# Transformer layer: normalised projections, local attention and top-eight mixture of experts

A Trainium2 kernel in raw Bass, and a series of changes to it. Each change is traced through the code, then its result is given.

`project` walks 4096 tokens in eight chunks of 512: the vector engine normalises a chunk into a three-slot `rows` ring, the tensor engine transposes it through PSUM and multiplies it with the weights, and the scalar engine copies the products out. `project` also picks eight experts per token, which `route` and `experts` run through rings of weight and token buffers. `attend` handles sixteen groups of four heads in eight steps each, with scores, exponentials and value products spread over the tensor, scalar and vector engines and two PSUM banks collecting the outputs. `merge` projects the heads and stores the result. Counted semaphores order the engines: a consumer waits for its producer's count, and a producer waits for the count that frees a slot or a bank.

## The inputs

The reference program's inputs, by name, type and shape:

~~~text
L0_attn_x: float32 [4, 1024, 256]
L0_attn_w_qkv: float32 [768, 256]
L0_attn_w_proj: float32 [256, 256]
L0_ffn_router_w: float32 [256, 64]
L0_ffn_shared_gate_w: float32 [256, 128]
L0_ffn_shared_up_w: float32 [256, 128]
L0_ffn_shared_down_w: float32 [128, 256]
L0_ffn_expert_gate_k: float32 [64, 256, 128]
L0_ffn_expert_up_k: float32 [64, 256, 128]
L0_ffn_expert_down_k: float32 [64, 128, 256]
~~~

## The kernel

This version passes the check below. Parts that the changes do not touch are left out, as marked.

~~~python
from contextlib import ExitStack
from itertools import count
import numpy as np
import concourse.bass as bass
from concourse import mybir
F32 = mybir.dt.float32
BF16 = mybir.dt.bfloat16
F16 = mybir.dt.float16
I32 = mybir.dt.int32
ALU = mybir.AluOpType
ACT = mybir.ActivationFunctionType
AX = mybir.AxisListType
P = 128
B, T, D = 4, 1024, 256
NTOK = B * T
NTILE = NTOK // P
NH, DK = 16, 16
TT = T // P
NE, K, I = 64, 8, 128
EPS = 1e-5
MAGIC = float(0x5F3759DF)
NEG = -1.0e30
CH = 512
NCH = NTOK // CH
TPC = CH // P
NSPLIT = 3
NQK, NROWS = 3, 3
Q_RUNS, K_RUNS = ((0, 3, 0), (3, 2, 1), (5, 1, 2)), ((0, 3, 0), (3, 2, 0), (5, 1, 0))
KS = 6 * DK
KM = KS + 2
NU = B * NH
HG = 4
NG = NU // HG
NQ = 2
GPB = NG // B
NB_ROUTED = (NTOK * K) // P + NE
W_COL = D
ROW = D + NE
WCOLS = 2 * 2 * I + D
XR = 16
WR = 16
WARM = 8
YR = 4
MB = 3
HIGH = NTOK // 2 - 1
MINE = float(1 << 20)
IOTA = 6 * P + 2 * MB
VALUE = IOTA + NB_ROUTED
NCONST = VALUE + NTILE
LAG = 2
CUT = TT // 2 + 1
PARTS = (0, CUT), (CUT, TT)
PACK, PACK_BITS = 4, 6
WORD = (1 << (PACK * PACK_BITS)) - 1
NUMBER = count()
class Chain:
    def __init__(self, engine, semaphore, base=0):
        self.engine, self.semaphore, self.base, self.n = engine, semaphore, base, 0
    def done(self, instruction):
        instruction.then_inc(self.semaphore, 1)
        self.n += 1
    def wait(self):
        self.engine.wait_ge(self.semaphore, self.base + self.n)
def project(nc, ctx, x, w_qk, w_vr, w_exp, c_f32, keep):
    q_d, k_d, rows_d = keep["q_d"], keep["k_d"], keep["rows_d"]
# ... lines 66 to 68 left out
    def sb(name, shape, dt=F32):
        return ctx.enter_context(nc.sbuf_tensor(name, shape, dt))
    def sem(name):
        return ctx.enter_context(nc.semaphore(name))
    parts = keep["wb"][:, 0:WARM * WCOLS].bitcast(BF16).rearrange("p (j o n t) -> p j o n t", j=2, o=4, n=NSPLIT)
    rows = sb("rows", [P, NROWS, TPC, ROW])
    wqk = sb("wqk", [P, 2, 2 * D])
    wvr = sb("wvr", [P, 2, D + NE])
# ... lines 77 to 83 left out
    best = sb("best", [P, TPC, K])
    rsum = sb("rsum", [P, 2, 2, TPC])
    XT, QK, VR, CNT = 0, 2, 5, 7
    totals = banks[CNT][:, TPC * NE:(TPC + 1) * NE]
    consts_in, weights_in = sem("consts_in"), sem("weights_in")
    x_in = [sem(f"x_in{c}") for c in range(NCH)]
    consts_ready = sem("consts_ready")
    dve_a, dve_b, dve_c = sem("dve_a"), sem("dve_b"), sem("dve_c")
    xn_ready, turned, xT_ready = sem("xn_ready"), sem("turned"), sem("xT_ready")
    qk_ready, hi_ready, rest_ready, mid_ready, lo_ready = (
        sem("qk_ready"), sem("hi_ready"), sem("rest_ready"), sem("mid_ready"), sem("lo_ready"))
    parts_out, rows_out, w_sh, shared_in = keep["parts_out"], keep["rows_out"], keep["w_sh"], keep["shared_in"]
    vr_ready, vr_free, ex_ready, aff_ready = sem("vr_ready"), sem("vr_free"), sem("ex_ready"), sem("aff_ready")
    chosen_ready, share_ready, count_ready, count_read = (
        sem("chosen_ready"), sem("share_ready"), sem("count_ready"), sem("count_read"))
    weights_ready, rows_ready = sem("weights_ready"), sem("rows_ready")
    def reach(engine, semaphore, value):
        if value > 0:
            engine.wait_ge(semaphore, value)
    def store_part(queue, c, o):
        for k in range(2):
            at = c // 2 * (D // (HG * DK)) + (o % 2) * 2 + k
            mine = parts[k * HG * DK:(k + 1) * HG * DK, c % 2, o, :, :]
            for first, n, part in Q_RUNS if o < 2 else ((0, NSPLIT, 0),):
                src = mine[:, part:part + 1, :].to_broadcast([HG * DK, n, CH]) if o < 2 else mine
                queue.dma_start((q_d, k_d)[o // 2][at, c % 2, first:first + n, :, :, :]
                                .rearrange("n d h t -> (d h) n t"), src).then_inc(parts_out[c % 2], 16)
    def sync(sp):
        def load(c):
            sp.dma_start(res[:, c * TPC:(c + 1) * TPC, :], x[c * TPC:(c + 1) * TPC, :, :]
                         .rearrange("n p c -> p n c")).then_inc(x_in[c], 16)
        load(0)
        sp.dma_start(consts[:, :], c_f32).then_inc(consts_in, 16)
        sp.dma_start(wvr[:, :, :], w_vr).then_inc(weights_in, 16)
        sp.dma_start(wqk[:, :, :], w_qk).then_inc(weights_in, 16)
        for c in range(1, NCH):
            load(c)
        sp.dma_start(w_sh[:, :], w_exp[NE, :, :]).then_inc(shared_in, 16)
        for c in range(NCH):
            for o in range(2 if c == NCH - 1 else 4):
                sp.wait_ge(lo_ready, c * 4 + o + 1)
                store_part(sp, c, o)
            sp.wait_ge(rows_ready, c + 1)
            sp.dma_start(rows_d[c * CH:(c + 1) * CH, :].rearrange("(n p) c -> p n c", p=P),
                         rows[:, c % NROWS, :, :]).then_inc(rows_out[c % NROWS], 16)
    def scalar(act):
        def copy_xT(c):
            act.wait_ge(turned, c + 1)
            nc.scalar.copy(xT_all[:, :, c * CH:(c + 1) * CH], keep["psum"][:, XT:XT + 2, :]).then_inc(xT_ready, 1)
        def take_vr(c, t):
            act.wait_ge(vr_ready, c * TPC + t + 1)
            nc.scalar.copy(v_sb[:, c // 2 * NH:(c // 2 + 1) * NH, c % 2 * TPC + t, :],
                           banks[VR + t % 2][:, 0:D].rearrange("p (h d) -> p h d", h=NH))
            if t == 0:
                reach(act, aff_ready, c - 1)
            nc.scalar.activation(ex[:, c % 2, t, :], banks[VR + t % 2][:, D:D + NE], ACT.Exp, scale=-1.0
                                 ).then_inc(vr_free, 1)
        def add_one(c):
            act.wait_ge(vr_free, (c + 1) * TPC)
            nc.scalar.activation(ex[:, c % 2, :, :], ex[:, c % 2, :, :], ACT.Copy, bias=1.0).then_inc(ex_ready, 1)
        def take_hi(c, o):
            if o == 0:
                reach(act, parts_out[c % 2], c // 2 * (16 * 16))
            act.wait_ge(qk_ready, c * 4 + o + 1)
            nc.scalar.activation(parts[:, c % 2, o, 0, :], banks[QK + (c * 4 + o) % NQK][:, :], ACT.Copy,
                                 scale=0.25 if o < 2 else 1.0).then_inc(hi_ready, 1)
        def take_mid(c, o):
            act.wait_ge(rest_ready, c * 4 + o + 1)
            nc.scalar.copy(parts[:, c % 2, o, 1, :], rest[:, (c * 4 + o) % NQK, :]).then_inc(mid_ready, 1)
        copy_xT(0)
        for c in range(NCH):
            take_vr(c, 0)
            if c > 0:
                take_mid(c - 1, 3)
            for t in range(1, TPC):
                take_vr(c, t)
            add_one(c)
            take_hi(c, 0)
            take_mid(c, 0)
            take_hi(c, 1)
            if c + 1 < NCH:
                copy_xT(c + 1)
            take_mid(c, 1)
            take_hi(c, 2)
            take_mid(c, 2)
            take_hi(c, 3)
        take_mid(NCH - 1, 3)
        for o in (2, 3):
            act.wait_ge(lo_ready, (NCH - 1) * 4 + o + 1)
            store_part(act, NCH - 1, o)
    def gpsimd(pool):
        for c in range(NCH):
# ... lines 176 to 183 left out
            pool.wait_ge(weights_ready, c + 1)
            nc.gpsimd.tensor_tensor(rows[:, c % NROWS, :, W_COL:W_COL + NE], weights[:, :, :],
                                    rsum[:, c % 2, 1, :].unsqueeze(2).to_broadcast([P, TPC, NE]),
                                    ALU.mult).then_inc(rows_ready, 1)
    def vector(dve):
        var, cho = Chain(dve, dve_a), Chain(dve, dve_b)
        def columns(c):
            first = 0 if c == 0 else (c - 1) % 2 * TPC
            return first, slice(0, TPC if c in (0, NCH - 1) else 2 * TPC)
        def moments(c):
            dve.wait_ge(x_in[c], 16)
            for t in range(TPC):
                var.done(nc.vector.bn_stats(stats[:, columns(c)[0] + t, :], res[:, c * TPC + t, :]))
        def sums(c):
            _, w = columns(c)
            var.wait()
            var.done(nc.vector.tensor_tensor(small[:, 0, w], stats[:, w, 1], stats[:, w, 4], ALU.add))
            var.done(nc.vector.tensor_tensor(small[:, 1, w], stats[:, w, 1], stats[:, w, 4], ALU.subtract))
            var.done(nc.vector.tensor_tensor(small[:, 2, w], stats[:, w, 2], stats[:, w, 5], ALU.add))
        def means(c):
            _, w = columns(c)
            var.wait()
            var.done(nc.vector.tensor_scalar(small[:, 5, w], small[:, 0, w], 0.5, None, ALU.mult))
            var.done(nc.vector.tensor_tensor(small[:, 1, w], small[:, 1, w], small[:, 1, w], ALU.mult))
            var.done(nc.vector.tensor_scalar(small[:, 2, w], small[:, 2, w], 1.0 / D, EPS, ALU.mult, ALU.add))
# ... lines 209 to 223 left out
        ROOT = 6, 4, 6, 9
# ... lines 225 to 238 left out
        def roots(c):
            sums(c)
            means(c)
            variance(c)
            halve(c)
            guess(c)
            for n in range(3):
                square(c, n)
                error(c)
                better(c, n)
        def normalise(c):
            var.wait()
            reach(dve, rows_out[c % NROWS], c // NROWS * 16)
            reach(dve, turned, c - NROWS + 1)
            for t in range(TPC):
                at = columns(c)[0] + t
                done = nc.vector.tensor_scalar(rows[:, c % NROWS, t, 0:D], res[:, c * TPC + t, :],
                                               small[:, 5, at:at + 1], small[:, 9, at:at + 1],
                                               ALU.subtract, ALU.mult)
            done.then_inc(xn_ready, 1)
        def leave(c, o):
            n = c * 4 + o
            dve.wait_ge(hi_ready, n + 1)
            reach(dve, lo_ready, n - NQK + 1)
            nc.vector.scalar_tensor_tensor(rest[:, n % NQK, :], banks[QK + n % NQK][:, :], 0.25 if o < 2 else 1.0,
                                           parts[:, c % 2, o, 0, :], ALU.mult, ALU.subtract
                                           ).then_inc(rest_ready, 1)
        def affinities(c):
            dve.wait_ge(ex_ready, c + 1)
            reach(dve, rows_ready, c - 1)
            nc.vector.reciprocal(aff[:, c % 2, :, :], ex[:, c % 2, :, :]).then_inc(aff_ready, 1)
        def maxima(c):
# ... lines 271 to 277 left out
        def add_best(c):
            cho.done(nc.vector.tensor_reduce(rsum[:, c % 2, 0, :], best[:, :, :], AX.X, ALU.add))
        def choose(c):
            cho.wait()
            nc.vector.tensor_scalar(chosen[:, (c + 1) * TPC:(c + 2) * TPC, :], marked[:, :, :], 0.0, None,
                                    ALU.is_lt).then_inc(chosen_ready, 1)
            cho.done(nc.vector.tensor_scalar(rsum[:, c % 2, 0, :], rsum[:, c % 2, 0, :], 1e-9, None, ALU.add))
        def share(c):
            cho.wait()
            dve.wait_ge(chosen_ready, c + 1)
            nc.vector.reciprocal(rsum[:, c % 2, 1, :], rsum[:, c % 2, 0, :]).then_inc(share_ready, 1)
        def count(c):
            dve.wait_ge(count_ready, c + 1)
            dve.wait_ge(dve_c, c + 1)
            nc.vector.tensor_tensor(slot[:, (c + 1) * TPC:(c + 2) * TPC, :],
                                    banks[CNT][:, 0:TPC * NE].rearrange("p (t e) -> p t e", t=TPC),
                                    base[:, c + 1:c + 2, :].to_broadcast([P, TPC, NE]), ALU.add)
            nc.vector.tensor_tensor(base[:, c + 2, :], base[:, c + 1, :], totals, ALU.add).then_inc(dve_c, 1)
            dve.sem_inc(count_read, 1)
        moments(0)
        roots(0)
        normalise(0)
        dve.wait_ge(consts_in, 16)
        nc.vector.tensor_copy(ident[:, :], consts[:, 0:P]).then_inc(consts_ready, 1)
        nc.vector.tensor_copy(cb[:, :], consts[:, P:6 * P]).then_inc(consts_ready, 1)
        nc.vector.tensor_copy(iota[:, :], consts[:, IOTA:IOTA + NB_ROUTED])
        nc.vector.memset(base[:, 1, :], 0.0).then_inc(dve_c, 1)
        moments(1)
        moments(2)
        roots(1)
        for c in range(NCH):
# ... lines 309 to 315 left out
            if n % 2 and n < NCH:
# ... lines 317 to 343 left out
                better(n, 2)
            else:
                leave(c, 0)
                affinities(c)
# ... lines 348 to 355 left out
                leave(c, 2)
                share(c)
        leave(NCH - 1, 3)
        count(NCH - 1)
    def tensor(pe, ahead):
        def transposes(c):
            pe.wait_ge(xn_ready, c + 1)
            reach(pe, xT_ready, c)
            for t in range(TPC):
                for h in range(2):
                    done = nc.tensor.transpose(banks[XT + h][:, t * P:(t + 1) * P],
                                               rows[:, c % NROWS, t, h * P:(h + 1) * P], ident[:, :])
            done.then_inc(turned, 1)
        def count(c):
            def tiles(first, n):
                at = (c + 1) * TPC + first
                return chosen[:, at:at + n, :].rearrange("p n e -> p (n e)")
            pe.wait_ge(chosen_ready, c + 1)
            reach(pe, count_read, c)
            nc.tensor.matmul(banks[CNT][:, 0:TPC * NE], before, tiles(0, TPC), start=True, stop=False,
                             skip_group_check=True)
            for t in range(1, TPC):
                nc.tensor.matmul(banks[CNT][:, t * NE:TPC * NE], ones_b, tiles(0, TPC - t), start=False,
                                 stop=(t == TPC - 1), skip_group_check=True)
            for t in range(TPC):
                done = nc.tensor.matmul(totals, ones_b, tiles(t, 1), start=(t == 0), stop=(t == TPC - 1),
                                        skip_group_check=True)
            done.then_inc(count_ready, 1)
        def values_affinities(c, t):
            reach(pe, vr_free, c * TPC + t - 1)
            for h in range(2):
                done = nc.tensor.matmul(banks[VR + t % 2][:, 0:D + NE],
                                        xT_all[:, h, c * CH + t * P:c * CH + (t + 1) * P], wvr[:, h, :],
                                        start=(h == 0), stop=(h == 1))
            done.then_inc(vr_ready, 1)
        def query_key(c, o):
            n = c * 4 + o
            reach(pe, rest_ready, n - NQK + 1)
            for h in range(2):
                done = nc.tensor.matmul(banks[QK + n % NQK][:, :], wqk[:, h, o * P:(o + 1) * P],
                                        xT_all[:, h, c * CH:(c + 1) * CH], start=(h == 0), stop=(h == 1))
            done.then_inc(qk_ready, 1)
        pe.wait_ge(consts_ready, 1)
        transposes(0)
        pe.wait_ge(consts_ready, 2)
        pe.wait_ge(weights_in, 32)
        for c in range(NCH):
            pe.wait_ge(xT_ready, c + 1)
            for t in range(TPC):
                values_affinities(c, t)
            if c > 0:
                count(c - 1)
            query_key(c, 0)
            query_key(c, 1)
            if c + 1 < NCH:
                transposes(c + 1)
            query_key(c, 2)
            query_key(c, 3)
        ahead(pe)
        count(NCH - 1)
# ... lines 416 to 419 left out
def load_weights(sp, keep, w_exp, e):
    place = e % WR
    sp.dma_start(keep["wb"][:, place * WCOLS:(place + 1) * WCOLS], w_exp[e, :, :]).then_inc(keep["w_in"][place], 16)
def fields(engine, table, n, at, most):
    regs = [engine.alloc_register(f"entry_{next(NUMBER)}") for k in range(n)]
    engine.load(regs, table[0:1, bass.ds(at, n)])
    return [bass.RuntimeValue.of_register_unchecked(reg, min_val=0, max_val=most) for reg in regs]
def unpack(words, k, most):
    word = words[k // PACK]
    return ((word >> (PACK_BITS * (k % PACK))) & ((1 << PACK_BITS) - 1)).with_bounds(min_val=0, max_val=most)
def expert_of(words, k):
    return unpack(words, k, NE - 1)
def place_of(words, k):
    word = words[k // PACK]
    return ((word >> (PACK_BITS * (k % PACK))) & (WR - 1)).with_bounds(min_val=0, max_val=WR - 1)
def route(nc, ctx, keep, w_exp, left):
# ... lines 436 to 439 left out
    def sb(name, shape, dt=F32):
        return ctx.enter_context(nc.sbuf_tensor(name, shape, dt))
    def sem(name):
        return ctx.enter_context(nc.semaphore(name))
    HB = 3
# ... lines 445 to 463 left out
    IDLE = NTOK // 2 // P
# ... lines 465 to 475 left out
    G, NUMS, U, Y = 0, 2, 4, 6
    def sync(sp):
        for j in range(2):
            sp.wait_ge(parts_out[j], 16 * 16 * (NCH // 2))
        for j in range(NROWS):
            sp.wait_ge(rows_out[j], 16 * len(range(j, NCH, NROWS)))
        sp.sem_inc(rows_stored, 1)
        for e in range(WARM):
# ... lines 484 to 592 left out
    def scalar(act):
        def silu(c):
            act.wait_ge(gu_ready, c + 1)
            if c > 1:
                act.wait_ge(act_ready, c - 1)
            nc.scalar.activation(gate[:, c % 2, :], banks[G + c % 2], ACT.Silu).then_inc(gate_ready, 1)
        def put(c, h):
            n = c * TPC + 2 * h
            act.wait_ge(y_taken, (c - 1) * 2 + h + 1)
            nc.scalar.copy(banks[Y + h], res[:, n:n + 2, :].rearrange("p n c -> p (n c)")).then_inc(x_put, 1)
        def take(c):
            for h in range(2):
                n = c * TPC + 2 * h
                act.wait_ge(y_ready, c * 2 + h + 1)
                nc.scalar.copy(res[:, n:n + 2, :].rearrange("p n c -> p (n c)"), banks[Y + h]
                               ).then_inc(y_taken, 1)
            if c + 1 < NCH:
                for h in range(2):
                    put(c + 1, h)
        def scale(n):
            act.wait_ge(lanes_ready, n + 1)
            if n >= HB:
                act.wait_ge(hot_used, n - HB + 1)
            nc.scalar.activation(hot_v[n % HB], hot_l[:, n % HB, :, :], ACT.Copy, scale=value[:, n:n + 1]
                                 ).then_inc(lanes_scaled, 1)
        silu(0)
        silu(1)
        take(0)
        silu(2)
        scale(0)
        take(1)
        for n in range(NTILE):
            c, t = divmod(n, TPC)
            if n > 0:
                scale(n)
            if t == 0 and c > 0 and c + 2 < NCH:
                silu(c + 2)
            if t == 1 and c > 0 and c + 1 < NCH:
                take(c + 1)
# ... lines 632 to 640 left out
    def ahead(pe):
        pe.wait_ge(shared_in, 16)
        gate_up(pe, 0, 0)
    def tensor(pe):
        def down(c, h):
            pe.wait_ge(act_ready, c + 1)
            if c > 0:
                pe.wait_ge(x_put, (c - 1) * 2 + h + 1)
            for t in (2 * h, 2 * h + 1):
                out = banks[Y + h][:, (t % 2) * D:(t % 2 + 1) * D]
                last = nc.tensor.matmul(out, aT[:, c % 2, t * P:(t + 1) * P], w_sh[:, 4 * I:4 * I + D],
                                        start=(c == 0 and t == 2 * h), stop=(c > 0), skip_group_check=True)
                if c == 0:
                    last = nc.tensor.matmul(out, ident[:, :], res[:, t, :], start=False, stop=True,
                                            skip_group_check=True)
            last.then_inc(y_ready, 1)
        def hots(n):
            bank = NUMS + n // (NTILE // 2)
            pe.wait_ge(blocks_ready, n + 1)
            pe.wait_ge(lanes_scaled, n + 1)
            for k in range(K):
                done = nc.tensor.matmul(banks[bank][:, 0:NB_ROUTED], hot_v[n % HB][:, k, :], hot_b[:, n % HB, k, :],
                                        start=(n % (NTILE // 2) == 0 and k == 0),
                                        stop=(n % (NTILE // 2) == NTILE // 2 - 1 and k == K - 1),
                                        skip_group_check=True)
            if n == 2 * TPC:
                pe.wait_ge(unused_ready, 1)
                done = nc.tensor.matmul(banks[NUMS][:, 0:NB_ROUTED], iota[0:1, 0:P], unused[0:1, :], start=False,
                                        stop=False, skip_group_check=True)
            done.then_inc(hot_used, 1)
        pe.wait_ge(rest_ready, 30)
        gate_up(pe, 0, 1)
        pe.wait_ge(vr_free, NTILE)
        for part in range(2):
            gate_up(pe, 1, part)
        pe.wait_ge(count_read, NCH)
        for h in range(2):
            down(0, h)
        for part in range(2):
            gate_up(pe, 2, part)
        for h in range(2):
            down(1, h)
        for n in range(NTILE):
            c, t = divmod(n, TPC)
            hots(n)
            if t < 2 and c + 3 < NCH:
                gate_up(pe, c + 3, t)
            if t >= 2 and c + 2 < NCH:
                down(c + 2, t - 2)
        pe.wait_ge(hot_used, NTILE)
        pe.sem_inc(tokens_ready, 1)
    return (sync, scalar, gpsimd, vector, tensor), ahead
LOADS = 1 + len(K_RUNS)
def load_stack(sp, keep, g, q, half, k):
    first, n, part = (0, KS // DK, 0) if k == 0 else K_RUNS[k - 1]
    which = min(k, 1)
    sp.dma_start(keep["qk"][first * DK:(first + n) * DK, q, which, :, half * CH:(half + 1) * CH],
                 keep[("q_d", "k_d")[which]][bass.ds(g, 1), half, part:part + n, :, :, :]
                 .rearrange("g n d h t -> (g n d) h t")).then_inc(keep["qk_in"][q][half], 16)
def load_stacks(sp, keep, g, q, half):
    for k in range(LOADS):
        load_stack(sp, keep, g, q, half, k)
def window(i):
    return max(i - 1, 0), min(i + 2, TT)
def opening_tiles(nc, ctx):
    def sb(name, shape, dt=F32):
        return ctx.enter_context(nc.sbuf_tensor(name, shape, dt))
    def sem(name):
        return ctx.enter_context(nc.semaphore(name))
# ... lines 710 to 718 left out
def experts(nc, ctx, keep, w_exp):
# ... lines 720 to 722 left out
    def sb(name, shape, dt=F32):
        return ctx.enter_context(nc.sbuf_tensor(name, shape, dt))
    def sem(name):
        return ctx.enter_context(nc.semaphore(name))
    def sems(name, n):
        return [sem(f"{name}{i}") for i in range(n)]
    NW, NX, NB, LEAD, XLEAD = 4, 4, 4, 4, 6
# ... lines 730 to 742 left out
    PX, GU, Y = 0, 2, 6
    LAST = NB_ROUTED // XR - 1
    OPEN = NB_ROUTED - HG * TT
    ALONE = OPEN + XLEAD
    TURN = HG * (CUT + 1)
# ... lines 748 to 751 left out
    def unit(slot):
        return divmod(slot - (slot > TURN), HG)
    def row_bank(i, r):
        return banks[PX + (0 if isinstance(i, int) and i * XR + r > ALONE else r % 2)]
    assert NB_ROUTED % XR == 0 and LAST > 1 and LAST % 2 == 1 and MB * P >= NB_ROUTED + WR
    def first(i):
        return isinstance(i, int) and i == 0
    def exists(i, r):
        return not isinstance(i, int) or i * XR + r < NB_ROUTED
    def reach(engine, semaphore, i, n):
        if not first(i) or n > 0:
            engine.wait_ge(semaphore, i * XR + n)
    def every(engine, step):
        step(0)
# ... lines 766 to 769 left out
    with nc.Block() as block:
        @block.sync
        def _(sp):
            def relay(e):
                sp.wait_ge(w_in[e % WR], 16 * (e // WR + 1))
                sp.sem_inc(landed, 1)
            def load(e):
                end = sp.value_load(ends_row[0:1, e - WR:e - WR + 1], min_val=0, max_val=NB_ROUTED)
                sp.wait_ge(y_ready, end + 1)
                load_weights(sp, keep, w_exp, e)
# ... lines 780 to 795 left out
        def _(pool):
            def step(i, q):
# ... lines 798 to 803 left out
                for r in range(XR):
# ... lines 805 to 807 left out
                    nc.gpsimd.indirect_dma_start(
                        out=xb[:, r, :], out_offset=None, in_=rows_d,
                        in_offset=bass.IndirectOffsetOnAxis(ap=idx_ring[:, q, r:r + 1], axis=0)
                    ).then_inc(x_in[r], 16)
            for q in range(2):
                step(0, q)
# ... lines 814 to 818 left out
        def _(pe):
            def turn_x(i, r):
                pe.wait_ge(x_in[r % XR], i * 16 + 16 * (r // XR + 1))
                reach(pe, xT_ready, i, r if isinstance(i, int) and i * XR + r > ALONE else r - 1)
                for h in range(2):
# ... lines 824 to 826 left out
            def gate_up(i, r):
                pe.wait_ge(wgu_ready, i * XR + r + 1)
                pe.wait_ge(xT_ready, i * XR + r + 1)
                reach(pe, act_ready, i, r - NB + 1)
                for part in range(2):
# ... lines 832 to 852 left out
            def score(slot):
                if slot == 0:
                    pe.wait_ge(xT_ready, ALONE)
                if slot > 0:
                    pe.wait_ge(s1_free, slot)
# ... lines 858 to 878 left out
        def _(act):
            def copy_x(i, r):
                reach(act, gu_ready, i, r - NX + 1)
                act.wait_ge(px_ready, i * XR + r + 1)
                nc.scalar.copy(xT[:, r % NX, :, :].rearrange("p h q -> p (h q)"), row_bank(i, r)[:, 0:D]
                               ).then_inc(xT_ready, 1)
            def silu(i, r):
                reach(act, act_ready, i, r - NB + 1)
# ... lines 887 to 920 left out
        def _(dve):
# ... lines 922 to 927 left out
            def take_y(i, r, e):
# ... lines 929 to 931 left out
                nc.vector.tensor_scalar(ys[:, r // 2 % YR, r % 2, :], banks[Y + r % 2][:, 0:D],
                                        xb[:, r % XR, bass.ds(e + W_COL, 1)], None, ALU.mult).then_inc(ys_ready, 1)
            def step(i):
                words = fields(dve, packed, XR // PACK, i * (XR // PACK), WORD)
# ... lines 936 to 976 left out
def attend(nc, ctx, keep, onorm, sums, w_proj):
# ... lines 978 to 981 left out
    def sb(name, shape, dt=F32):
        return ctx.enter_context(nc.sbuf_tensor(name, shape, dt))
    def sem(name):
        return ctx.enter_context(nc.semaphore(name))
    def sems(name, n):
        return [sem(f"{name}{i}") for i in range(n)]
    LA = TT
    HT = TT // 2
    HTOK = HT * P
# ... lines 991 to 996 left out
    LUMP = 2
    NP = 2 * LUMP
# ... lines 999 to 1004 left out
    RING = 3
# ... lines 1006 to 1008 left out
    idx_ready, pool_tick, y_in, y_summed, y_added = (
        sem("idx_ready"), sem("pool_tick"), sems("y_in", 2), sem("y_summed"), sem("y_added"))
    def is_first(g):
        return isinstance(g, int) and g == 0
    def reach(engine, semaphore, value):
        if not isinstance(value, int) or value > 0:
            engine.wait_ge(semaphore, value)
    def q_ahead(g, j):
        ahead, i = divmod(j + LA, TT)
        return None if isinstance(g, int) and g + ahead >= NG else (ahead, i)
    NAHEAD = HG * TT
    LATE_AT, EARLY_AT = 0, 5
    ENTRY = {}
    numbers = iter(range(NAHEAD + 1, 1 << 20))
    for g in range(NG):
        for j in range(TT):
            if g + 1 < NG:
                for hh in range(HG):
                    ENTRY["max", g, j, hh] = next(numbers)
            if j == LATE_AT:
                ENTRY["late", g] = next(numbers)
            if j == EARLY_AT and g + 1 < NG:
                ENTRY["early", g] = next(numbers)
    def is_last(g):
        return isinstance(g, int) and g == NG - 1
    def ahead_entry(g, j, hh):
        return ENTRY["max", g, j, hh]
    def ring_bank(entry):
        return banks[S1 + entry % RING]
    def key_bank(j, hh):
        return banks[S2 + (j * HG + hh) % 3]
    def key_back(j, hh):
        return {0: 2, 1: 2, 2: 5}.get(j * HG + hh, 3)
    SUMS = {(1, 0): (0, 0), (1, 2): (0, 1), (2, 0): (0, 2), (2, 1): (0, 3), (2, 3): (0, 4),
            (5, 0): (1, 0), (5, 2): (1, 1), (6, 0): (1, 2), (6, 1): (1, 3), (6, 3): (1, 4)}
    with nc.Block() as block:
# ... lines 1045 to 1067 left out
        def _(pe):
# ... lines 1069 to 1075 left out
            def scores_q(g, q, i, hh):
                lo, hi = window(i)
                reach(pe, s1_free, ahead_entry(g, i, hh) - (RING - 1))
                nc.tensor.matmul(ring_bank(ahead_entry(g, i, hh))[:, 0:(hi - lo) * P], qk[0:KS, q, 0, hh, i * P:(i + 1) * P],
                                 qk[0:KS, q, 1, hh, lo * P:hi * P], start=True, stop=True).then_inc(s1_ready, 1)
            def scores_k(g, q, j, hh):
                lo, hi = window(j)
                reach(pe, p_ready, g * (HG * TT) + (j * HG + hh - key_back(j, hh) + 1))
                nc.tensor.matmul(key_bank(j, hh)[:, 0:(hi - lo) * P], qk[0:KM, q, 1, hh, j * P:(j + 1) * P],
                                 qk[0:KM, q, 0, hh, lo * P:hi * P], start=True, stop=False, skip_group_check=True)
                masks(key_bank(j, hh), j, (hi - lo) * P).then_inc(s2_ready, 1)
            def values(j, part):
                lo, hi = window(j)
                cut = HT if lo < HT < hi else lo + 2
                a, b = ((lo, cut), (cut, hi))[part]
                if a == b:
                    return
                bank = a // HT
                for hh in range(HG):
                    last = nc.tensor.matmul(
                        banks[OB + bank][32 * hh:32 * hh + 32, (a - HT * bank) * P:(b - HT * bank) * P],
                        va[:, hh, j, :], pT[:, (j % NP) * HG + hh, (a - lo) * P:(b - lo) * P],
                        start=(part == 0 and j == 0) or (part == 1 and j == 3),
                        stop=(part, j) in ((0, 4), (0, 7)), skip_group_check=True)
                if b == hi:
                    last.then_inc(pv_done, 1)
            def turn_maxima(done, part, entry):
                a, b = PARTS[part]
                pe.wait_ge(nmax_ready, done)
                reach(pe, s1_free, entry - (RING - 1))
                pe.sem_inc(pe_tick, 1)
                turned_maxima = ring_bank(entry).bitcast(BF16)
                nc.tensor.transpose(turned_maxima[0:2 * HG * (b - a), 0:P], nmax_b[part][:, :, :, :]
                                    .rearrange("p h s t -> p (h s t)"), ident_b).then_inc(s1_ready, 1)
            def tile_of(t):
                return slice(t * P, (t + 1) * P)
            def turn_outputs(g, half):
                pe.wait_ge(o_read, g * 2 + half + 1)
                for t in range(HT):
                    last = nc.tensor.transpose(banks[OB + half][:, tile_of(t)], oT[:, tile_of(HT * half + t)],
                                               ident[:, :])
                last.then_inc(outs_turned, 1)
            def lump(g, first):
                pe.wait_ge(p_ready, g * (HG * TT) + HG * (first + LUMP))
                for j in range(first, first + LUMP):
                    before_values(g, j)
                    for part in range(2):
                        values(j, part)
            def before_values(g, j):
                if j == 0:
                    pe.wait_ge(va_ready, g * 2 + 1)
                    reach(pe, o_taken, g * 2 - 1)
                if j == 3:
                    reach(pe, o_taken, g * 2)
                if j == HT:
                    pe.wait_ge(va_ready, g * 2 + 2)
            def group(g):
                for j in range(TT):
                    step(g, g // 2, g % 2, j)
            def step(g, b, q, j):
# ... lines 1136 to 1138 left out
                if j == CUT - 1:
                    pe.wait_ge(nrow_in[1], g * (16 * HG) + 16 * HG)
                if ahead is not None:
                    i = ahead[1]
                    carry, qq = divmod(q + ahead[0], 2)
                    if i in (0, 3):
                        pe.wait_ge(qk_in[qq][i // 3], (b + carry) * (16 * LOADS) + 16 * LOADS)
                before = (g, j - LUMP) if j > 0 else (g - 1, TT - LUMP)
                exists = j % LUMP == 0 and (j > 0 or not is_first(g))
                for hh in range(HG):
                    scores_k(g, q, j, hh)
                    if ahead is not None:
                        scores_q(g, qq, i, hh)
                if exists:
                    lump(*before)
                if j == LATE_AT:
                    turn_maxima(g * 2 + 2, 1, ENTRY["late", g])
                if j in (0, 1) and not is_first(g):
                    turn_outputs(g - 1, j)
                if j == EARLY_AT and not is_last(g):
                    turn_maxima(g * 2 + 3, 0, ENTRY["early", g])
            pe.wait_ge(va_const, 2)
            for g in range(NG):
                group(g)
            turn_outputs(NG - 1, 0)
            lump(NG - 1, TT - LUMP)
            turn_outputs(NG - 1, 1)
        @block.scalar
        def _(act):
            def exponentials(g, j, hh):
                lo, hi = window(j)
                if hh == 0:
                    reach(act, pv_done, g * TT + (j - NP + 1))
                act.wait_ge(s2_ready, g * (HG * TT) + (j * HG + hh + 1))
                nc.scalar.activation(pT[:, (j % NP) * HG + hh, 0:(hi - lo) * P], key_bank(j, hh)[:, 0:(hi - lo) * P],
                                     ACT.Exp).then_inc(p_ready, 1)
            def copy_slots(i, h):
                reach(act, y_in[h], i * (16 * K))
                nc.scalar.copy(idx_ring[:, h, :].unsqueeze(1), idx8[:, bass.ds(i * 2 + h, 1), :]).then_inc(idx_ready, 1)
            def copy_values(g, half):
                for hh in range(HG):
                    last = nc.scalar.copy(va[:, hh, half * HT:(half + 1) * HT, 0:DK],
                                          v_sb[:, bass.ds(g * HG + hh, 1), half * HT:(half + 1) * HT, :]
                                          .rearrange("p o t d -> p (o t) d"))
                last.then_inc(va_ready, 1)
            def copy_outputs(g, half):
                act.wait_ge(pv_done, g * TT + (HT + 1, TT)[half])
                if not is_first(g):
                    act.wait_ge(outs_turned, g * 2 - 1 + half)
                nc.scalar.copy(oT[:, half * HTOK:(half + 1) * HTOK], banks[OB + half]).then_inc(o_read, 1)
            def take_outputs(g, half):
                act.wait_ge(outs_turned, g * 2 + half + 1)
                o = banks[OB + half].rearrange("p (t h c) -> p t h c", t=HT, h=HG)
                tiles = slice(half * HT, (half + 1) * HT)
                nc.scalar.copy(onorm[:, tiles, g, :].rearrange("p t (h d) -> p t h d", h=HG), o[:, :, :, 0:DK])
                nc.scalar.copy(sums[:, tiles, g, :], o[:, :, :, DK]).then_inc(o_taken, 1)
            def group(g):
                for j in range(TT):
                    for hh in range(HG):
                        exponentials(g, j, hh)
                        if not is_first(g) and (j, hh) in ((1, 3), (3, 0)):
                            take_outputs(g - 1, j // 2)
                        if hh == 1:
                            if j == 1 and not is_first(g):
                                copy_outputs(g - 1, 1)
                                copy_values(g, 1)
                            if j == 5 and not (isinstance(g, int) and g == NG - 1):
                                act.wait_ge(pv_done, g * TT + HT)
                                copy_values(g + 1, 0)
                            if j == 7:
                                copy_outputs(g, 0)
                    if j in (2, 6) and not is_last(g):
                        copy_slots(g + 1, j // 4)
            for h in range(2):
# ... lines 1213 to 1215 left out
            for g in range(NG):
                group(g)
            take_outputs(NG - 1, 0)
            copy_outputs(NG - 1, 1)
            take_outputs(NG - 1, 1)
        @block.vector
        def _(dve):
# ... lines 1223 to 1246 left out
            DIVIDE_AT = 0, 2, 4
# ... lines 1248 to 1259 left out
                def add(to, a, b):
                    nc.vector.tensor_tensor(to, a, b, ALU.add).then_inc(y_summed, 1)
# ... lines 1262 to 1297 left out
        def _(pool):
            PACE, EARLY = HG * TT // (2 * K), 2
# ... lines 1300 to 1321 left out
def merge(nc, ctx, keep, onorm, sums, out):
    ident, banks, res = (keep[name] for name in ("ident", "banks", "res"))
    def sb(name, shape, dt=F32):
        return ctx.enter_context(nc.sbuf_tensor(name, shape, dt))
    def sem(name):
        return ctx.enter_context(nc.semaphore(name))
# ... lines 1328 to 1330 left out
    AHEAD = 4
# ... lines 1332 to 1335 left out
    with nc.Block() as block:
        @block.sync
        def _(sp):
            for n in range(NTILE):
                sp.wait_ge(proj_read, n + 1)
                sp.dma_start(out[n, :, :], res[:, n, :]).then_inc(stored, 16)
            sp.wait_ge(stored, 16 * NTILE)
        @block.tensor
        def _(pe):
            def turn(n):
# ... lines 1346 to 1349 left out
                for h in range(2):
                    last = nc.tensor.transpose(banks[n % 2][:, h * P:(h + 1) * P],
                                               heads[:, n % TT, n // TT, h * P:(h + 1) * P], ident[:, :])
                last.then_inc(turned, 1)
            turn(0)
            turn(1)
# ... lines 1356 to 1367 left out
        def _(act):
            for n in range(NTILE):
                if n > 1:
                    act.wait_ge(proj_ready, n - 1)
                act.wait_ge(turned, n + 1)
                nc.scalar.copy(oT2[:, n % 2, :, :].rearrange("p h q -> p (h q)"), banks[n % 2][:, 0:D]
                               ).then_inc(turned_read, 1)
# ... lines 1375 to 1391 left out
def build(nc, x, w_qk, w_vr, w_proj, w_exp, c_f32, out):
    with ExitStack() as ctx:
        def sb(name, shape, dt=F32):
            return ctx.enter_context(nc.sbuf_tensor(name, shape, dt))
        def dram(name, shape, dt=F32):
            return nc.dram_tensor(name, shape, dt, kind="Internal").ap()
        psum = ctx.enter_context(nc.psum_tensor("psum", [P, 8, 512], F32))
        keep = {
# ... lines 1400 to 1414 left out
            "qk_in": [[ctx.enter_context(nc.semaphore(f"qk_in{q}{half}")) for half in range(2)] for q in range(NQ)],
            "y_out": [ctx.enter_context(nc.semaphore(f"y_out{r}")) for r in range(YR)],
            "parts_out": [ctx.enter_context(nc.semaphore(f"parts_out{j}")) for j in range(2)],
            "rows_out": [ctx.enter_context(nc.semaphore(f"rows_out{j}")) for j in range(NROWS)],
            "wp_in": ctx.enter_context(nc.semaphore("wp_in")),
            "shared_in": ctx.enter_context(nc.semaphore("shared_in")),
            "w_in": [ctx.enter_context(nc.semaphore(f"wb_in{i}")) for i in range(WR)],
# ... lines 1422 to 1426 left out
        with ExitStack() as routing:
            def rt(name, shape, dt=F32):
                return routing.enter_context(nc.sbuf_tensor(name, shape, dt))
# ... lines 1430 to 1437 left out
                    def _(sp):
                        first[0](sp)
                        then[0](sp)
                    @block.scalar
                    def _(act):
                        first[1](act)
                        then[1](act)
                    @block.gpsimd
                    def _(pool):
                        first[2](pool)
                        then[2](pool)
# ... lines 1449 to 1481 left out
def kernel(L0_attn_x, L0_attn_w_qkv, L0_attn_w_proj, L0_ffn_router_w, L0_ffn_shared_gate_w,
# ... lines 1483 to 1486 left out
    def halves(w):
        return np.ascontiguousarray(w.reshape(2, P, -1).transpose(1, 0, 2))
# ... lines 1489 to 1503 left out
    ins = [nc.dram_tensor("in_" + k, a.shape, mybir.dt.from_np(a.dtype), kind="ExternalInput").ap()
           for k, a in arrays.items()]
    out = nc.dram_tensor("out", (NTILE, P, D), F32, kind="ExternalOutput").ap()
# ... lines 1507 to 1510 left out
~~~

## The check

Each version is built for the chip and then run in the instruction-level simulator with its race detector on. The run must end, and the outputs must be finite and agree with the reference within bounds. A version can fail by a data race (a PSUM bank conflict among them), a semaphore race, a deadlock, NaN or inf, wrong values, a read of memory that it has not written, or a refusal by the build. The simulator fills memory that was never written with NaN and refuses most reads of bytes that still belong to an earlier tile.

## Change 1, to the kernel above

This one passes the check and is taken as given; some later changes start from it.

~~~diff
--- before.py
+++ after.py
@@ -100,6 +100,10 @@
     def reach(engine, semaphore, value):
         if value > 0:
             engine.wait_ge(semaphore, value)
+    HALF = TPC // 2
+    def load_half(queue, half, semaphore):
+        queue.dma_start(res[:, half * HALF:(half + 1) * HALF, :], x[half * HALF:(half + 1) * HALF, :, :]
+                        .rearrange("n p c -> p n c")).then_inc(semaphore, 16)
     def store_part(queue, c, o):
         for k in range(2):
             at = c // 2 * (D // (HG * DK)) + (o % 2) * 2 + k
~~~

## Change 2, to the kernel above

~~~diff
--- before.py
+++ after.py
@@ -1018,6 +1018,7 @@
         return None if isinstance(g, int) and g + ahead >= NG else (ahead, i)
     NAHEAD = HG * TT
     LATE_AT, EARLY_AT = 0, 5
+    TURNS_AT, TAKES_AT = (1, 3), ((2, 1), (4, 1))
     ENTRY = {}
     numbers = iter(range(NAHEAD + 1, 1 << 20))
     for g in range(NG):
@@ -1115,12 +1116,14 @@
                     last = nc.tensor.transpose(banks[OB + half][:, tile_of(t)], oT[:, tile_of(HT * half + t)],
                                                ident[:, :])
                 last.then_inc(outs_turned, 1)
-            def lump(g, first):
+            def lump(g, first, between=None):
                 pe.wait_ge(p_ready, g * (HG * TT) + HG * (first + LUMP))
                 for j in range(first, first + LUMP):
                     before_values(g, j)
                     for part in range(2):
                         values(j, part)
+                    if j == first and between is not None:
+                        turn_maxima(*between)
             def before_values(g, j):
                 if j == 0:
                     pe.wait_ge(va_ready, g * 2 + 1)
@@ -1196,8 +1199,8 @@
                 for j in range(TT):
                     for hh in range(HG):
                         exponentials(g, j, hh)
-                        if not is_first(g) and (j, hh) in ((1, 3), (3, 0)):
-                            take_outputs(g - 1, j // 2)
+                        if not is_first(g) and (j, hh) in TAKES_AT:
+                            take_outputs(g - 1, TAKES_AT.index((j, hh)))
                         if hh == 1:
                             if j == 1 and not is_first(g):
                                 copy_outputs(g - 1, 1)
~~~

The change gives `lump` an optional `between` argument, names the positions `TURNS_AT` and `TAKES_AT`, and has the scalar engine run `take_outputs` at the `TAKES_AT` positions. Two things are to be checked: whether each `o_taken` wait in `before_values` can be met without `take_outputs` needing later tensor-engine work, and whether `banks[OB + half]` keeps the turned outputs until `take_outputs` has read them.

For g > 0, `take_outputs(g - 1, 0)` now follows `exponentials(g, 2, 1)` and raises `o_taken` to 2g-1; `take_outputs(g - 1, 1)` follows `exponentials(g, 4, 1)` and raises it to 2g. `before_values` asks for these counts in `lump(g, 0)` at step 2 and in `lump(g, 2)` at step 4. Each step issues its four `scores_k` ahead of the lump, the last needing `p_ready` only at 32g+9 or 32g+17, the exponential of hh = 0. The `pv_done` waits, 8g-1 and 8g+1, are covered by the lumps of steps 0 and 2. `take_outputs` itself needs `outs_turned` at 2g-1 and 2g, raised in steps 0 and 1. Nothing it needs lies behind the waiting lump.

`values` for j = 0 to 2 covers output tiles below 4, so it writes only `banks[OB]`; tile 4 first appears at j = 3, in `banks[OB + 1]`. The first overwrite of each bank stands behind 2g-1 or 2g, raised by the last copy of `take_outputs` on a strict FIFO queue. Both banks keep the turned outputs until they are read.

Verdict: it passes the check.

Result: the version passed the check.

## Change 3, on top of change 1

~~~diff
--- before.py
+++ after.py
@@ -87,6 +87,7 @@
     totals = banks[CNT][:, TPC * NE:(TPC + 1) * NE]
     consts_in, weights_in = sem("consts_in"), sem("weights_in")
     x_in = [sem(f"x_in{c}") for c in range(NCH)]
+    x_late, tile_normal, tile_turned, tile_copied = sem("x_late"), sem("tile_normal"), sem("tile_turned"), sem("tile_copied")
     consts_ready = sem("consts_ready")
     dve_a, dve_b, dve_c = sem("dve_a"), sem("dve_b"), sem("dve_c")
     xn_ready, turned, xT_ready = sem("xn_ready"), sem("turned"), sem("xT_ready")
@@ -116,7 +117,7 @@
         def load(c):
             sp.dma_start(res[:, c * TPC:(c + 1) * TPC, :], x[c * TPC:(c + 1) * TPC, :, :]
                          .rearrange("n p c -> p n c")).then_inc(x_in[c], 16)
-        load(0)
+        load_half(sp, 0, x_in[0])
         sp.dma_start(consts[:, :], c_f32).then_inc(consts_in, 16)
         sp.dma_start(wvr[:, :, :], w_vr).then_inc(weights_in, 16)
         sp.dma_start(wqk[:, :, :], w_qk).then_inc(weights_in, 16)
@@ -132,7 +133,7 @@
                          rows[:, c % NROWS, :, :]).then_inc(rows_out[c % NROWS], 16)
     def scalar(act):
         def copy_xT(c):
-            act.wait_ge(turned, c + 1)
+            act.wait_ge(turned, c)
             nc.scalar.copy(xT_all[:, :, c * CH:(c + 1) * CH], keep["psum"][:, XT:XT + 2, :]).then_inc(xT_ready, 1)
         def take_vr(c, t):
             act.wait_ge(vr_ready, c * TPC + t + 1)
@@ -154,7 +155,18 @@
         def take_mid(c, o):
             act.wait_ge(rest_ready, c * 4 + o + 1)
             nc.scalar.copy(parts[:, c % 2, o, 1, :], rest[:, (c * 4 + o) % NQK, :]).then_inc(mid_ready, 1)
-        copy_xT(0)
+        def copy_consts():
+            act.wait_ge(consts_in, 16)
+            nc.scalar.copy(ident[:, :], consts[:, 0:P]).then_inc(consts_ready, 1)
+            nc.scalar.copy(cb[:, :], consts[:, P:6 * P]).then_inc(consts_ready, 1)
+        def copy_tile(t):
+            act.wait_ge(tile_turned, t + 1)
+            nc.scalar.copy(xT_all[:, :, t * P:(t + 1) * P], keep["psum"][:, XT:XT + 2, t * P:(t + 1) * P]
+                           ).then_inc(tile_copied if t < TPC - 1 else xT_ready, 1)
+        load_half(act, 1, x_late)
+        copy_consts()
+        for t in range(TPC):
+            copy_tile(t)
         for c in range(NCH):
             take_vr(c, 0)
             if c > 0:
@@ -197,6 +209,8 @@
         def moments(c):
             dve.wait_ge(x_in[c], 16)
             for t in range(TPC):
+                if c == 0 and t == HALF:
+                    dve.wait_ge(x_late, 16)
                 var.done(nc.vector.bn_stats(stats[:, columns(c)[0] + t, :], res[:, c * TPC + t, :]))
         def sums(c):
             _, w = columns(c)
@@ -253,13 +267,18 @@
         def normalise(c):
             var.wait()
             reach(dve, rows_out[c % NROWS], c // NROWS * 16)
-            reach(dve, turned, c - NROWS + 1)
+            if c >= NROWS:
+                dve.wait_ge(tile_turned, TPC)
+            reach(dve, turned, c - NROWS)
             for t in range(TPC):
                 at = columns(c)[0] + t
                 done = nc.vector.tensor_scalar(rows[:, c % NROWS, t, 0:D], res[:, c * TPC + t, :],
                                                small[:, 5, at:at + 1], small[:, 9, at:at + 1],
                                                ALU.subtract, ALU.mult)
-            done.then_inc(xn_ready, 1)
+                if c == 0:
+                    done.then_inc(tile_normal, 1)
+            if c > 0:
+                done.then_inc(xn_ready, 1)
         def leave(c, o):
             n = c * 4 + o
             dve.wait_ge(hi_ready, n + 1)
@@ -302,8 +321,6 @@
         roots(0)
         normalise(0)
         dve.wait_ge(consts_in, 16)
-        nc.vector.tensor_copy(ident[:, :], consts[:, 0:P]).then_inc(consts_ready, 1)
-        nc.vector.tensor_copy(cb[:, :], consts[:, P:6 * P]).then_inc(consts_ready, 1)
         nc.vector.tensor_copy(iota[:, :], consts[:, IOTA:IOTA + NB_ROUTED])
         nc.vector.memset(base[:, 1, :], 0.0).then_inc(dve_c, 1)
         moments(1)
@@ -363,13 +380,19 @@
         count(NCH - 1)
     def tensor(pe, ahead):
         def transposes(c):
-            pe.wait_ge(xn_ready, c + 1)
-            reach(pe, xT_ready, c)
+            if c > 0:
+                pe.wait_ge(xn_ready, c)
+                pe.wait_ge(xT_ready, c)
             for t in range(TPC):
+                if c == 0:
+                    pe.wait_ge(tile_normal, t + 1)
                 for h in range(2):
                     done = nc.tensor.transpose(banks[XT + h][:, t * P:(t + 1) * P],
                                                rows[:, c % NROWS, t, h * P:(h + 1) * P], ident[:, :])
-            done.then_inc(turned, 1)
+                if c == 0:
+                    done.then_inc(tile_turned, 1)
+            if c > 0:
+                done.then_inc(turned, 1)
         def count(c):
             def tiles(first, n):
                 at = (c + 1) * TPC + first
@@ -404,8 +427,13 @@
         pe.wait_ge(consts_ready, 2)
         pe.wait_ge(weights_in, 32)
         for c in range(NCH):
-            pe.wait_ge(xT_ready, c + 1)
+            if c > 0:
+                pe.wait_ge(xT_ready, c + 1)
             for t in range(TPC):
+                if c == 0 and t < TPC - 1:
+                    pe.wait_ge(tile_copied, t + 1)
+                elif c == 0:
+                    pe.wait_ge(xT_ready, 1)
                 values_affinities(c, t)
             if c > 0:
                 count(c - 1)
~~~

The change splits the first chunk's load over two queues, moves the `ident` and `cb` copies to the scalar engine, and normalises, transposes and copies that chunk tile by tile. Two things are to be checked: whether `copy_tile` and the following tile's transposes are kept from accessing one PSUM bank together, and whether every wait on `turned` and `xn_ready` matches counts that now start at the second chunk.

`XT` is 0, and `transposes(0)` writes every tile t to columns `t * P:(t + 1) * P` of `banks[XT + h]`, so all eight transposes land in banks 0 and 1. `copy_tile(t)` reads `keep["psum"][:, XT:XT + 2, t * P:(t + 1) * P]`, the same two banks, after `tile_turned` reaches t+1. For `copy_tile(0)` that count covers the first pair of transposes. The six that follow wait only on `tile_normal`, raised by the vector engine; none waits on `tile_copied`. While the scalar engine reads bank 0, the tensor engine is free to write bank 0 in the same partitions. The columns differ, but the Trainium skill's page "PSUM — Partial Sum Buffer" says that two engines on one bank and quadrant collide even at disjoint columns.

The counts from the second chunk agree: `transposes(c)` awaits `xn_ready` at c, `copy_xT(c)` awaits `turned` at c, and `normalise(3)` awaits `tile_turned` at 4 for chunk 0's slot. That leaves the unordered read and write of bank 0, a race that can corrupt data on a chip too.

Verdict: it fails with a data race.

Result: the version failed with a data race.

~~~text
PsumBankConflict: PSUM bank conflict (core 0): Activation READ(psum) and the earlier PE WRITE(psum) both use PSUM bank 0, partitions 0-31, and nothing orders them: the earlier instruction is PE instruction #5 and engine Activation is only synchronized with PE instructions through #2. Two engines may not access one 2048-byte PSUM bank within the same 32-partition quadrant at the same time, reads included and whether or not their bytes overlap (here partitions 0-127 on PE and 0-127 on Activation): the bank is one single-ported RAM per partition and the hardware does not arbitrate. On trn2 the NEFF runs to completion and NRT reports TRAINIUM_NC_ERROR_TYPE_PSUM_COLLISION (NRT_EXEC_COMPLETED_WITH_ERR, code 1004), a colliding read can return corrupted data and a colliding Activation or DVE write is mostly dropped; measured for every pairing of a PE write, an Activation read or write and a DVE read or write in one block, clean across quadrants and across banks. Order the two with a semaphore wait, or put them on different banks. (neuron-cc's scheduler fences such pairs, in a pass concourse does not run; Tile serializes the accesses to each PSUM bank.)
[cut]
~~~

## Change 4, on top of change 1

This one passes the check and is taken as given; some later changes start from it.

~~~diff
--- before.py
+++ after.py
@@ -87,6 +87,7 @@
     totals = banks[CNT][:, TPC * NE:(TPC + 1) * NE]
     consts_in, weights_in = sem("consts_in"), sem("weights_in")
     x_in = [sem(f"x_in{c}") for c in range(NCH)]
+    x_late, tile_normal, tile_turned, tile_copied = sem("x_late"), sem("tile_normal"), sem("tile_turned"), sem("tile_copied")
     consts_ready = sem("consts_ready")
     dve_a, dve_b, dve_c = sem("dve_a"), sem("dve_b"), sem("dve_c")
     xn_ready, turned, xT_ready = sem("xn_ready"), sem("turned"), sem("xT_ready")
@@ -116,7 +117,7 @@
         def load(c):
             sp.dma_start(res[:, c * TPC:(c + 1) * TPC, :], x[c * TPC:(c + 1) * TPC, :, :]
                          .rearrange("n p c -> p n c")).then_inc(x_in[c], 16)
-        load(0)
+        load_half(sp, 0, x_in[0])
         sp.dma_start(consts[:, :], c_f32).then_inc(consts_in, 16)
         sp.dma_start(wvr[:, :, :], w_vr).then_inc(weights_in, 16)
         sp.dma_start(wqk[:, :, :], w_qk).then_inc(weights_in, 16)
@@ -132,7 +133,7 @@
                          rows[:, c % NROWS, :, :]).then_inc(rows_out[c % NROWS], 16)
     def scalar(act):
         def copy_xT(c):
-            act.wait_ge(turned, c + 1)
+            act.wait_ge(turned, c)
             nc.scalar.copy(xT_all[:, :, c * CH:(c + 1) * CH], keep["psum"][:, XT:XT + 2, :]).then_inc(xT_ready, 1)
         def take_vr(c, t):
             act.wait_ge(vr_ready, c * TPC + t + 1)
@@ -154,7 +155,18 @@
         def take_mid(c, o):
             act.wait_ge(rest_ready, c * 4 + o + 1)
             nc.scalar.copy(parts[:, c % 2, o, 1, :], rest[:, (c * 4 + o) % NQK, :]).then_inc(mid_ready, 1)
-        copy_xT(0)
+        def copy_consts():
+            act.wait_ge(consts_in, 16)
+            nc.scalar.copy(ident[:, :], consts[:, 0:P]).then_inc(consts_ready, 1)
+            nc.scalar.copy(cb[:, :], consts[:, P:6 * P]).then_inc(consts_ready, 1)
+        def copy_tile(t):
+            act.wait_ge(tile_turned, t + 1)
+            nc.scalar.copy(xT_all[:, :, t * P:(t + 1) * P], banks[XT + t][:, 0:D].rearrange("p (h q) -> p h q", h=2)
+                           ).then_inc(tile_copied if t < TPC - 1 else xT_ready, 1)
+        load_half(act, 1, x_late)
+        copy_consts()
+        for t in range(TPC):
+            copy_tile(t)
         for c in range(NCH):
             take_vr(c, 0)
             if c > 0:
@@ -197,6 +209,8 @@
         def moments(c):
             dve.wait_ge(x_in[c], 16)
             for t in range(TPC):
+                if c == 0 and t == HALF:
+                    dve.wait_ge(x_late, 16)
                 var.done(nc.vector.bn_stats(stats[:, columns(c)[0] + t, :], res[:, c * TPC + t, :]))
         def sums(c):
             _, w = columns(c)
@@ -259,7 +273,10 @@
                 done = nc.vector.tensor_scalar(rows[:, c % NROWS, t, 0:D], res[:, c * TPC + t, :],
                                                small[:, 5, at:at + 1], small[:, 9, at:at + 1],
                                                ALU.subtract, ALU.mult)
-            done.then_inc(xn_ready, 1)
+                if c == 0:
+                    done.then_inc(tile_normal, 1)
+            if c > 0:
+                done.then_inc(xn_ready, 1)
         def leave(c, o):
             n = c * 4 + o
             dve.wait_ge(hi_ready, n + 1)
@@ -302,8 +319,6 @@
         roots(0)
         normalise(0)
         dve.wait_ge(consts_in, 16)
-        nc.vector.tensor_copy(ident[:, :], consts[:, 0:P]).then_inc(consts_ready, 1)
-        nc.vector.tensor_copy(cb[:, :], consts[:, P:6 * P]).then_inc(consts_ready, 1)
         nc.vector.tensor_copy(iota[:, :], consts[:, IOTA:IOTA + NB_ROUTED])
         nc.vector.memset(base[:, 1, :], 0.0).then_inc(dve_c, 1)
         moments(1)
@@ -363,13 +378,20 @@
         count(NCH - 1)
     def tensor(pe, ahead):
         def transposes(c):
-            pe.wait_ge(xn_ready, c + 1)
-            reach(pe, xT_ready, c)
+            if c > 0:
+                pe.wait_ge(xn_ready, c)
+                pe.wait_ge(xT_ready, c)
             for t in range(TPC):
+                if c == 0:
+                    pe.wait_ge(tile_normal, t + 1)
                 for h in range(2):
-                    done = nc.tensor.transpose(banks[XT + h][:, t * P:(t + 1) * P],
+                    out = banks[XT + t][:, h * P:(h + 1) * P] if c == 0 else banks[XT + h][:, t * P:(t + 1) * P]
+                    done = nc.tensor.transpose(out,
                                                rows[:, c % NROWS, t, h * P:(h + 1) * P], ident[:, :])
-            done.then_inc(turned, 1)
+                if c == 0:
+                    done.then_inc(tile_turned, 1)
+            if c > 0:
+                done.then_inc(turned, 1)
         def count(c):
             def tiles(first, n):
                 at = (c + 1) * TPC + first
@@ -404,8 +426,13 @@
         pe.wait_ge(consts_ready, 2)
         pe.wait_ge(weights_in, 32)
         for c in range(NCH):
-            pe.wait_ge(xT_ready, c + 1)
+            if c > 0:
+                pe.wait_ge(xT_ready, c + 1)
             for t in range(TPC):
+                if c == 0 and t < TPC - 1:
+                    pe.wait_ge(tile_copied, t + 1)
+                elif c == 0:
+                    pe.wait_ge(xT_ready, 1)
                 values_affinities(c, t)
             if c > 0:
                 count(c - 1)
~~~

## Change 5, on top of change 2

~~~diff
--- before.py
+++ after.py
@@ -1152,12 +1152,13 @@
                     scores_k(g, q, j, hh)
                     if ahead is not None:
                         scores_q(g, qq, i, hh)
+                late = (g * 2 + 2, 1, ENTRY["late", g])
                 if exists:
-                    lump(*before)
-                if j == LATE_AT:
-                    turn_maxima(g * 2 + 2, 1, ENTRY["late", g])
-                if j in (0, 1) and not is_first(g):
-                    turn_outputs(g - 1, j)
+                    lump(*before, between=late if j == LATE_AT else None)
+                elif j == LATE_AT:
+                    turn_maxima(*late)
+                if j in TURNS_AT and not is_first(g):
+                    turn_outputs(g - 1, TURNS_AT.index(j))
                 if j == EARLY_AT and not is_last(g):
                     turn_maxima(g * 2 + 3, 0, ENTRY["early", g])
             pe.wait_ge(va_const, 2)
@@ -1199,8 +1200,8 @@
                 for j in range(TT):
                     for hh in range(HG):
                         exponentials(g, j, hh)
-                        if not is_first(g) and (j, hh) in TAKES_AT:
-                            take_outputs(g - 1, TAKES_AT.index((j, hh)))
+                        if not is_first(g) and (j, hh) in ((1, 3), (3, 0)):
+                            take_outputs(g - 1, j // 2)
                         if hh == 1:
                             if j == 1 and not is_first(g):
                                 copy_outputs(g - 1, 1)
~~~

The change passes the late `turn_maxima` into `lump`, moves `turn_outputs` to the `TURNS_AT` steps, and puts `take_outputs` at `(1, 3)` and `(3, 0)`. Two things are to be checked: whether the tensor engine can reach each `turn_outputs` while the scalar engine waits on `outs_turned` in `take_outputs`, and whether `turn_maxima` between two `values` steps leaves the `OB` accumulation intact and its own waits satisfiable.

`TURNS_AT` puts `turn_outputs(g - 1, 0)` in step 1 and `turn_outputs(g - 1, 1)` in step 3, after each step's scores. The scalar engine blocks on `outs_turned` after `exponentials(g, 1, 3)` and `exponentials(g, 3, 0)`, with `p_ready` at 32g+8 and 32g+13. The last `scores_k` of step 1 needs 32g+5 and that of step 3 needs 32g+13, so both are issued. `o_read` at 2g-1 comes from step 7 of the previous group, and at 2g from `copy_outputs` at (1, 1). The `o_taken` counts 2g-1 and 2g then arrive before the lumps of steps 2 and 4 use them. Both turns are reachable.

In step 0 `turn_maxima` runs between `values` for j = 6 and j = 7. It writes a `ring_bank`, and a transpose clears written-bits only in its own bank, so the sums in `banks[OB + 1]` stay open; j = 7 carries no start. Its maxima belong to tiles 5 to 7 of group g, scored in steps 5 to 7 before, and `s1_free` counts entries at least three back, all issued ahead of the lump. Its waits are satisfiable.

Verdict: it passes the check.

Result: the version passed the check.

## Change 6, on top of change 4

~~~diff
--- before.py
+++ after.py
@@ -133,7 +133,7 @@
                          rows[:, c % NROWS, :, :]).then_inc(rows_out[c % NROWS], 16)
     def scalar(act):
         def copy_xT(c):
-            act.wait_ge(turned, c)
+            act.wait_ge(turned, c + 1)
             nc.scalar.copy(xT_all[:, :, c * CH:(c + 1) * CH], keep["psum"][:, XT:XT + 2, :]).then_inc(xT_ready, 1)
         def take_vr(c, t):
             act.wait_ge(vr_ready, c * TPC + t + 1)
@@ -267,7 +267,9 @@
         def normalise(c):
             var.wait()
             reach(dve, rows_out[c % NROWS], c // NROWS * 16)
-            reach(dve, turned, c - NROWS + 1)
+            if c >= NROWS:
+                dve.wait_ge(tile_turned, TPC)
+            reach(dve, turned, c - NROWS)
             for t in range(TPC):
                 at = columns(c)[0] + t
                 done = nc.vector.tensor_scalar(rows[:, c % NROWS, t, 0:D], res[:, c * TPC + t, :],
~~~

The change makes `copy_xT` wait for `turned` to reach `c + 1`, and makes `normalise` wait on `tile_turned` and on `turned` at `c - NROWS`. Two things are to be checked: whether `transposes` can raise `turned` to the value `copy_xT` awaits before it needs the resulting `xT_ready`, and whether the waits in `normalise` cover the last transpose reading the `rows` slot being rewritten.

Chunk 0's transposes raise `tile_turned`; only `transposes(c)` with c > 0 raises `turned`, once each. `xT_ready` reaches 1 with the fourth `copy_tile` and 2 with `copy_xT(1)`. In iteration 0 the tensor engine runs `transposes(1)`, bringing `turned` to 1, then `query_key(0, 2)` and `query_key(0, 3)`; the latter needs `rest_ready` at 1, fed by `take_hi(0, 0)`, which precedes `copy_xT(1)` on the scalar queue. Iteration 1 then opens with `pe.wait_ge(xT_ready, c + 1)`, a wait for 2. That 2 comes from `copy_xT(1)`, whose wait is `turned` at 2. The second increment of `turned` belongs to `transposes(2)`, which stands later in iteration 1. The scalar engine waits for the tensor engine and the tensor engine for the scalar engine, with `turned` at 1 and `xT_ready` at 1.

In `normalise`, chunk 3 reuses chunk 0's slot behind `tile_turned` at 4, and chunk 4 reuses chunk 1's behind `turned` at 1, so the `rows` slots are covered. That protection does not touch the circle, and neither engine moves again.

Verdict: it deadlocks.

Result: the version deadlocked.

~~~text
DeadlockException: Deadlock detected!
simulate(): machine quiescent with 30 timeline(s) still parked — deadlock:
  core 0 I-1667: parked on SemWait { wait: SyncWait { sync_type: semaphore, id: 151, ant_name: Some("xT_ready"), wait_mode: sem_ge_imm, wait_value: Some(2), wait_reg: None }, receive_overhead_ns: 12 }
  core 0 I-296: parked on SemWait { wait: SyncWait { sync_type: semaphore, id: 150, ant_name: Some("turned"), wait_mode: sem_ge_imm, wait_value: Some(2), wait_reg: None }, receive_overhead_ns: 8 }
  core 0 I-298: parked on DeviceAcquire { device: Engine { engine: Activation, component: WAIT_STAGE }, role: OTHER, parts: DeviceParts { mask: 65535, mode: 0 } }
  core 0 I-300: parked on DeviceAcquire { device: Engine { engine: Activation, component: WAIT_STAGE }, role: OTHER, parts: DeviceParts { mask: 65535, mode: 0 } }
[cut]
~~~

## Change 7, on top of change 4

~~~diff
--- before.py
+++ after.py
@@ -117,7 +117,7 @@
         def load(c):
             sp.dma_start(res[:, c * TPC:(c + 1) * TPC, :], x[c * TPC:(c + 1) * TPC, :, :]
                          .rearrange("n p c -> p n c")).then_inc(x_in[c], 16)
-        load_half(sp, 0, x_in[0])
+        load(0)
         sp.dma_start(consts[:, :], c_f32).then_inc(consts_in, 16)
         sp.dma_start(wvr[:, :, :], w_vr).then_inc(weights_in, 16)
         sp.dma_start(wqk[:, :, :], w_qk).then_inc(weights_in, 16)
@@ -267,7 +267,9 @@
         def normalise(c):
             var.wait()
             reach(dve, rows_out[c % NROWS], c // NROWS * 16)
-            reach(dve, turned, c - NROWS + 1)
+            if c >= NROWS:
+                dve.wait_ge(tile_turned, TPC)
+            reach(dve, turned, c - NROWS)
             for t in range(TPC):
                 at = columns(c)[0] + t
                 done = nc.vector.tensor_scalar(rows[:, c % NROWS, t, 0:D], res[:, c * TPC + t, :],
~~~

The change loads the whole first chunk through `load(0)` on the sync queue, keeping the scalar queue's `load_half`, and makes `normalise` wait on `tile_turned` and on `turned` at `c - NROWS`. Two things are to be checked: whether all writes to the second half of that chunk in `res` are ordered against each other, and whether `normalise` rewrites a `rows` slot only after its transposes have read it.

`TPC` is 4 and `HALF` is 2. `load(0)` on the sync queue writes `res[:, 0:4, :]` and raises `x_in[0]`; `load_half(act, 1, x_late)` on the scalar queue writes `res[:, 2:4, :]` and raises `x_late`. The second is the first thing that `scalar` issues, with no wait ahead of it, and `load(0)` is the first that `sync` issues. The two semaphores are awaited in `moments`, on the vector engine, which orders its reads after both transfers but not one transfer after the other. The Trainium skill's page "DMA: Bandwidth & Descriptors" leaves only a waited completion semaphore to order two transfers. Tiles 2 and 3 of `res` therefore have two unordered writers.

In `normalise`, chunk 3 takes chunk 0's slot behind `tile_turned` at 4, and each later chunk c takes its slot behind `turned` at c-3, the count of `transposes(c - 3)`. The `rows` ring is safe. Both transfers bring the same bytes of `x` and `moments` awaits both, so a chip would read right values; the race detector still refuses two unordered writes.

Verdict: it fails with a data race.

Result: the version failed with a data race.

~~~text
RaceCondition: Single-core race (core 0)
WRITE(res) without proper synchronization with prior op WRITE(res) that updates x_in0 to 16, but this WRITE only waited on x_in0 >= 0. Both are SDMA packets (numbered per (queue, engine) ring, over the whole run, in the order their producers registered them): prior is packets on HWDGE queue of SP (qSPDynamicHW) engines 0,1,2,3,4,5,6,7,8,9,10,11,12,13,14,15 (#0 on engine 0); current is packets on HWDGE queue of Activation (qActDynamicHW) engines 0,1,2,3,4,5,6,7,8,9,10,11,12,13,14,15 (#0 on engine 0): different DMA queues, and nothing but a waited semaphore orders packets across queues. Remedy:  [cut]
[cut]
~~~
